# Edge-list loading and the engine schedule of the first block of `stage_project`

A Trainium2 kernel in raw Bass, reviewed for correctness before it was run.

## The reference

~~~python
import numpy as np
import jax
import jax.numpy as jnp
def _softmax(x, axis=-1):
    return jax.nn.softmax(x, axis=axis)
def _gelu(x):
    return jax.nn.gelu(x, approximate=True)
def _silu(x):
    return jax.nn.silu(x)
def _sigmoid(x):
    return jax.nn.sigmoid(x)
def _layernorm(x, axis=-1, eps=1e-05):
    m = jnp.mean(x, axis=axis, keepdims=True)
    v = jnp.var(x, axis=axis, keepdims=True)
    return (x - m) / jnp.sqrt(v + eps)
def _scatter_add(tgt, idx, src, axis=0):
    return tgt.at[idx].add(src)
def _segment_sum(src, seg, n):
    return jax.ops.segment_sum(src, seg, n)
kernel_name = 'mk_gps_d1_gnn_r16_fa4546'
def setup_inputs(seed: int=0):
    np.random.seed(seed)
    _w = jnp.asarray
    def _rec_inputs():
        import jax
        import jax.numpy as jnp
        _gk = jax.random.key(seed)
        x = -0.0003713 + 1 * jax.random.normal(jax.random.fold_in(_gk, 1), (3125, 256), jnp.float32)
        _s = jax.random.randint(jax.random.fold_in(_gk, 2), (50000,), 0, 3125, jnp.int32)
        _d = jax.random.randint(jax.random.fold_in(_gk, 3), (50000,), 0, 3125, jnp.int32)
        _loop = jnp.arange(3125, dtype=jnp.int32)
        src = jnp.concatenate([_s, _d, _loop])
        dst = jnp.concatenate([_d, _s, _loop])
        _o = jnp.argsort(dst, stable=True)
        src = src[_o]
        dst = dst[_o]
        return (x, src, dst)
    x, src, dst = _rec_inputs()
    def _L0_gnn_setup():
        import jax, jax.numpy as jnp
        import numpy as np
        N, F, H, D = (3125, 256, 4, 64)
        E = 50000
        LN_EPS = 1e-05
        def _layernorm(x, g, b):
            mu = jnp.mean(x, axis=-1, keepdims=True)
            var = jnp.mean(jnp.square(x - mu), axis=-1, keepdims=True)
            return (x - mu) * jax.lax.rsqrt(var + LN_EPS) * g + b
        key = jax.random.key(seed)
        ks = jax.random.split(key, 12)
        s = 1.0 / np.sqrt(F)
        return {'feat': jax.random.normal(ks[0], (N, F), dtype=jnp.float32), 'src': jax.random.randint(ks[1], (E,), 0, N, dtype=jnp.int32), 'dst': jax.random.randint(ks[2], (E,), 0, N, dtype=jnp.int32), 'Wq': jax.random.uniform(ks[3], (F, H * D), jnp.float32, -s, s), 'Wk': jax.random.uniform(ks[4], (F, H * D), jnp.float32, -s, s), 'Wv': jax.random.uniform(ks[5], (F, H * D), jnp.float32, -s, s), 'ln_g': jnp.ones((F,), jnp.float32), 'ln_b': jnp.zeros((F,), jnp.float32), 'W1': jax.random.uniform(ks[6], (F, 4 * F), jnp.float32, -s, s), 'b1': jnp.zeros((4 * F,), jnp.float32), 'alpha': jnp.full((4 * F,), 0.25, jnp.float32), 'W2': jax.random.uniform(ks[7], (4 * F, F), jnp.float32, -s / 2.0, s / 2.0), 'b2': jnp.zeros((F,), jnp.float32)}
    _L0_gnn_all = _L0_gnn_setup()
    _L0_gnn_in = {k: v for k, v in _L0_gnn_all.items() if k in ('Wq', 'Wk', 'Wv', 'ln_g', 'ln_b', 'W1', 'b1', 'alpha', 'W2', 'b2')}
    del _L0_gnn_all
    def _L0_mix_setup():
        import jax, jax.numpy as jnp
        import numpy as np
        A, Bc, Cc = (0.5, 1.0, 1.0)
        H = 8
        EPS = 1e-12
        def _normalize(t):
            n = jnp.linalg.norm(t, axis=-1, keepdims=True)
            return t / jnp.maximum(n, EPS)
        key = jax.random.key(seed)
        ks = jax.random.split(key, 5)
        B, N, C = (8, 128, 256)
        D = C // H
        x = jax.random.normal(ks[0], (B, N, C), dtype=jnp.float32)
        Wqkv = jax.random.normal(ks[1], (3 * H * D, C), dtype=jnp.float32) * 0.02
        bqkv = jnp.zeros((3 * H * D,), dtype=jnp.float32)
        Wproj = jax.random.normal(ks[2], (C, H * D), dtype=jnp.float32) * 0.02
        bproj = jnp.zeros((C,), dtype=jnp.float32)
        temperature = jnp.ones((1, H, 1, 1), dtype=jnp.float32)
        return {'x': x, 'Wqkv': Wqkv, 'bqkv': bqkv, 'Wproj': Wproj, 'bproj': bproj, 'temperature': temperature}
    _L0_mix_all = _L0_mix_setup()
    _L0_mix_in = {k: v for k, v in _L0_mix_all.items() if k in ('Wqkv', 'bqkv', 'Wproj', 'bproj', 'temperature')}
    del _L0_mix_all
    def _L0_ffn_setup():
        import jax, jax.numpy as jnp
        import numpy as np
        TOP_K = 2
        LN_EPS = 1e-05
        key = jax.random.key(seed)
        ks = jax.random.split(key, 8)
        B, S, D, E, H = (16, 1024, 256, 8, 1024)
        x = jax.random.normal(ks[0], (B, S, D), dtype=jnp.float32)
        Wr = jax.random.normal(ks[1], (D, E), dtype=jnp.float32) * 0.1
        br = jnp.zeros((E,), dtype=jnp.float32)
        ln_g = jnp.ones((E, D), dtype=jnp.float32)
        ln_b = jnp.zeros((E, D), dtype=jnp.float32)
        W1 = jax.random.normal(ks[2], (E, D, H), dtype=jnp.float32) * (1.0 / np.sqrt(D))
        b1 = jnp.zeros((E, H), dtype=jnp.float32)
        W2 = jax.random.normal(ks[3], (E, H, D), dtype=jnp.float32) * (1.0 / np.sqrt(H))
        b2 = jnp.zeros((E, D), dtype=jnp.float32)
        return {'x': x, 'Wr': Wr, 'br': br, 'ln_g': ln_g, 'ln_b': ln_b, 'W1': W1, 'b1': b1, 'W2': W2, 'b2': b2}
    _L0_ffn_all = _L0_ffn_setup()
    _L0_ffn_in = {k: v for k, v in _L0_ffn_all.items() if k in ('Wr', 'br', 'ln_g', 'ln_b', 'W1', 'b1', 'W2', 'b2')}
    del _L0_ffn_all
    return {'x': x, 'src': src, 'dst': dst, 'L0_gnn_Wq': _L0_gnn_in['Wq'], 'L0_gnn_Wk': _L0_gnn_in['Wk'], 'L0_gnn_Wv': _L0_gnn_in['Wv'], 'L0_gnn_ln_g': _L0_gnn_in['ln_g'], 'L0_gnn_ln_b': _L0_gnn_in['ln_b'], 'L0_gnn_W1': _L0_gnn_in['W1'], 'L0_gnn_b1': _L0_gnn_in['b1'], 'L0_gnn_alpha': _L0_gnn_in['alpha'], 'L0_gnn_W2': _L0_gnn_in['W2'], 'L0_gnn_b2': _L0_gnn_in['b2'], 'L0_mix_Wqkv': _L0_mix_in['Wqkv'], 'L0_mix_bqkv': _L0_mix_in['bqkv'], 'L0_mix_Wproj': _L0_mix_in['Wproj'], 'L0_mix_bproj': _L0_mix_in['bproj'], 'L0_mix_temperature': _L0_mix_in['temperature'], 'L0_ffn_Wr': _L0_ffn_in['Wr'], 'L0_ffn_br': _L0_ffn_in['br'], 'L0_ffn_ln_g': _L0_ffn_in['ln_g'], 'L0_ffn_ln_b': _L0_ffn_in['ln_b'], 'L0_ffn_W1': _L0_ffn_in['W1'], 'L0_ffn_b1': _L0_ffn_in['b1'], 'L0_ffn_W2': _L0_ffn_in['W2'], 'L0_ffn_b2': _L0_ffn_in['b2']}
def reference(x, src, dst, L0_gnn_Wq, L0_gnn_Wk, L0_gnn_Wv, L0_gnn_ln_g, L0_gnn_ln_b, L0_gnn_W1, L0_gnn_b1, L0_gnn_alpha, L0_gnn_W2, L0_gnn_b2, L0_mix_Wqkv, L0_mix_bqkv, L0_mix_Wproj, L0_mix_bproj, L0_mix_temperature, L0_ffn_Wr, L0_ffn_br, L0_ffn_ln_g, L0_ffn_ln_b, L0_ffn_W1, L0_ffn_b1, L0_ffn_W2, L0_ffn_b2):
    import jax
    import jax.numpy as jnp
    def _L0_gnn_ref(feat, src, dst, Wq, Wk, Wv, ln_g, ln_b, W1, b1, alpha, W2, b2):
        import jax, jax.numpy as jnp
        import numpy as np
        N, F, H, D = (3125, 256, 4, 64)
        E = 50000
        LN_EPS = 1e-05
        def _layernorm(x, g, b):
            mu = jnp.mean(x, axis=-1, keepdims=True)
            var = jnp.mean(jnp.square(x - mu), axis=-1, keepdims=True)
            return (x - mu) * jax.lax.rsqrt(var + LN_EPS) * g + b
        feat_c = jax.lax.stop_gradient(feat)
        q = (feat @ Wq).reshape(N, H, D)
        k = (feat_c @ Wk).reshape(N, H, D)
        v = (feat_c @ Wv).reshape(N, H, D)
        e = jnp.einsum('ehd,ehd->eh', k[src], q[dst]) / jnp.sqrt(jnp.float32(H * D))
        emax = jax.ops.segment_max(e, dst, num_segments=N)
        ex = jnp.exp(e - emax[dst])
        denom = jax.ops.segment_sum(ex, dst, num_segments=N)
        a = ex / denom[dst]
        m = v[src] * a[..., None]
        ft2 = jax.ops.segment_sum(m, dst, num_segments=N).reshape(N, F)
        rst = ft2 + feat
        rst = _layernorm(rst, ln_g, ln_b)
        h = rst @ W1 + b1
        h = jnp.where(h > 0, h, alpha * h)
        ffn = h @ W2 + b2
        rst = _layernorm(rst + ffn, ln_g, ln_b)
        return rst
    def _L0_mix_ref(x, Wqkv, bqkv, Wproj, bproj, temperature):
        import jax, jax.numpy as jnp
        import numpy as np
        A, Bc, Cc = (0.5, 1.0, 1.0)
        H = 8
        EPS = 1e-12
        def _normalize(t):
            n = jnp.linalg.norm(t, axis=-1, keepdims=True)
            return t / jnp.maximum(n, EPS)
        B, N, C = x.shape
        D = C // H
        scale = float(D) ** 0.25
        qkv = (x @ Wqkv.T + bqkv).reshape(B, N, 3, H, D)
        qkv = jnp.transpose(qkv, (2, 0, 3, 1, 4))
        q, k, v = (qkv[0], qkv[1], qkv[2])
        q = q * scale
        v1 = jnp.concatenate([jnp.ones((B, H, N, 1), dtype=v.dtype), v], axis=-1)
        qn = _normalize(q) * (scale * temperature)
        kn = _normalize(k) * scale
        vN = v1 / N
        kv_mod = jnp.einsum('bhni,bhnj,bhne->bhije', kn, kn, vN)
        kv = jnp.einsum('bhnd,bhne->bhde', kn, vN)
        vsum = jnp.sum(vN, axis=-2)[:, :, None, :]
        y = A * jnp.einsum('bhni,bhnj,bhije->bhne', qn, qn, kv_mod) + scale ** 2 * Bc * jnp.einsum('bhnd,bhde->bhne', qn, kv) + scale ** 4 * Cc * vsum
        y_norm, y = (y[..., :1], y[..., 1:])
        y = y / y_norm
        out = jnp.transpose(y, (0, 2, 1, 3)).reshape(B, N, H * D)
        return out @ Wproj.T + bproj
    def _L0_ffn_ref(x, Wr, br, ln_g, ln_b, W1, b1, W2, b2):
        import jax, jax.numpy as jnp
        import numpy as np
        TOP_K = 2
        LN_EPS = 1e-05
        B, S, D = x.shape
        N = B * S
        xt = x.reshape(N, D)
        logits = xt @ Wr + br
        probs = jax.nn.softmax(logits, axis=-1)
        top_p, top_idx = jax.lax.top_k(probs, TOP_K)
        weights = top_p / top_p.sum(axis=-1, keepdims=True)
        mu = xt.mean(axis=-1, keepdims=True)
        var = ((xt - mu) ** 2).mean(axis=-1, keepdims=True)
        xn = (xt - mu) * jax.lax.rsqrt(var + LN_EPS)
        xe = xn[None, :, :] * ln_g[:, None, :] + ln_b[:, None, :]
        h = jax.nn.gelu(jnp.einsum('end,edh->enh', xe, W1) + b1[:, None, :], approximate=False)
        y = jnp.einsum('enh,ehd->end', h, W2) + b2[:, None, :]
        y_tok = jnp.transpose(y, (1, 0, 2))
        sel = jnp.take_along_axis(y_tok, top_idx[:, :, None], axis=1)
        out = (weights[:, :, None] * sel).sum(axis=1)
        return out.reshape(B, S, D)
    xn = _layernorm(x, axis=-1)
    x = x + _L0_gnn_ref(xn, src, dst, L0_gnn_Wq, L0_gnn_Wk, L0_gnn_Wv, L0_gnn_ln_g, L0_gnn_ln_b, L0_gnn_W1, L0_gnn_b1, L0_gnn_alpha, L0_gnn_W2, L0_gnn_b2) + _L0_mix_ref(xn[None], L0_mix_Wqkv, L0_mix_bqkv, L0_mix_Wproj, L0_mix_bproj, L0_mix_temperature)[0]
    x = x + _L0_ffn_ref(_layernorm(x, axis=-1)[None], L0_ffn_Wr, L0_ffn_br, L0_ffn_ln_g, L0_ffn_ln_b, L0_ffn_W1, L0_ffn_b1, L0_ffn_W2, L0_ffn_b2)[0]
    return x
_drawn_inputs = setup_inputs
def setup_inputs(seed=0):
    import zlib
    import numpy as np
    out = dict(_drawn_inputs(seed))
    spreads = {'L0_gnn_ln_g': (1.0, 0.2),
     'L0_gnn_ln_b': (0.0, 0.1),
     'L0_gnn_b1': (0.0, 0.283),
     'L0_gnn_alpha': (0.25, 0.6),
     'L0_gnn_b2': (0.0, 0.1),
     'L0_mix_bqkv': (0.0, 0.308),
     'L0_mix_bproj': (0.0, 0.1),
     'L0_mix_temperature': (1.0, 0.6),
     'L0_ffn_br': (0.0, 0.1),
     'L0_ffn_ln_g': (1.0, 0.2),
     'L0_ffn_ln_b': (0.0, 0.315),
     'L0_ffn_b1': (0.0, 0.313),
     'L0_ffn_b2': (0.0, 0.1)}
    factors = {'L0_gnn_Wq': 3.249, 'L0_gnn_Wk': 3.223, 'L0_mix_Wqkv': 32.173}
    for name, (base, spread) in spreads.items():
        noise = np.random.default_rng([zlib.crc32(name.encode()), seed]).standard_normal(out[name].shape)
        drawn = base * np.exp(spread * noise) if base else spread * noise
        out[name] = jnp.asarray(drawn.astype(out[name].dtype))
    for name, factor in factors.items():
        out[name] = (out[name] * factor).astype(out[name].dtype)
    return out
~~~

## The kernel before

This version passed the check below.

Parts that the change does not touch are left out, as marked.

~~~python
from contextlib import ExitStack
import numpy as np
import concourse.bass as bass
from concourse import mybir
F32 = mybir.dt.float32
BF16 = mybir.dt.bfloat16
I32 = mybir.dt.int32
ALU = mybir.AluOpType
ACT = mybir.ActivationFunctionType
AX = mybir.AxisListType
ds = bass.ds
N = 3125
F = 256
FC = F // 128
TP = 125
NT = N // TP
U = 5
HG = 4
DG = F // HG
HM = 8
DM = F // HM
NPAIR = DM * (DM - 1) // 2
PB = 124
NPB = NPAIR // PB
V1 = DM + 1
EDGES = 2 * 50000 + N
EJ = 4
GE = EJ * 128
N_GROUPS = -(-EDGES // GE)
G_PAD = 208
E_PAD = G_PAD * GE
ET_PAD = G_PAD * EJ
N_STEPS = N_GROUPS + NT - 1
K_RING, V_RING = 8, 16
CHUNKS = 32
CE = E_PAD // CHUNKS
SLOTS = N_STEPS // NT
HW = HM // 2 * V1
NEX = 8
HID = 4 * F
HB = HID // 128
MT = 256
NMT = (2 * N + NEX * (MT - 1)) // MT
ROWS = NMT * MT
RW = F + 2
BIG = 1e30
EPS = 1e-5
SCALE = float(DM) ** 0.25
MIX_BLOCKS = ((2, 3, 4), (5, 0, 1))
PAD_DST = 4000
class Shared:
    pass
class Order:
    def __init__(self, eng, sem, base=0):
        self.eng, self.sem, self.base, self.n = eng, sem, base, 0
    def __call__(self, ins):
        ins.then_inc(self.sem, 1)
        self.n += 1
        self.eng.wait_ge(self.sem, self.base + self.n)
def bcast(ap, *shape):
    return ap.broadcast_to(list(shape))
def over_tiles(eng, body, n=NT, unroll=U):
# ... lines 63 to 77 left out
class Memory:
# ... lines 79 to 83 left out
    def __exit__(self, *e):
        self.stack.__exit__(*e)
        for sem in self.held:
            self.nc.gpsimd.sem_clear(sem)
            self.nc.release_semaphore(sem)
    def sb(self, name, shape, dt=F32):
        return self.stack.enter_context(self.nc.sbuf_tensor(name, list(shape), dt))
    def ps(self, name, shape, dt=F32):
        return self.stack.enter_context(self.nc.psum_tensor(name, list(shape), dt))
    def sem(self, name):
        self.held.append(self.nc.alloc_semaphore(name))
        return self.held[-1]
    def gather_sems(self, name, n):
        return [self.nc.alloc_semaphore(f"{name}{i}") for i in range(n)]
    def sems(self, name, n):
        return [self.sem(f"{name}{i}") for i in range(n)]
    def block(self):
        return self.stack.enter_context(self.nc.Block())
def finish_stats(dve, order, st, mean, var, tmp):
    m_even, m_odd, q_even, q_odd = (st[:, :, i] for i in (1, 4, 2, 5))
    order(dve.tensor_tensor(tmp[:, 0, :], m_even, m_odd, ALU.add))
# ... lines 105 to 107 left out
    order(dve.tensor_tensor(tmp[:, 3, :], q_even, q_odd, ALU.add))
    order(dve.tensor_scalar(tmp[:, 4, :], tmp[:, 3, :], 1.0 / F, EPS, ALU.mult, ALU.add))
    return dve.scalar_tensor_tensor(var[:, :], tmp[:, 2, :], 0.25, tmp[:, 4, :], ALU.mult, ALU.add)
def stage_project(nc, a, t, m):
    wqk = m.sb("wqk", [128, FC, 2 * F])
    mean, rstd = m.sb("mean", [TP, NT]), m.sb("rstd", [TP, NT])
    with Memory(nc) as s:
        wst = s.sb("wst", [128, 6, F])
        wpst = s.sb("wpst", [128, FC, F])
        edge_i = s.sb("edge_i", [G_PAD // 2, 2, 2, GE], I32)
        edge_f = s.sb("edge_f", [G_PAD // 2, 2, 2, GE])
        st, var = s.sb("st", [TP, NT, 6]), s.sb("var", [TP, NT])
        std, tmp = s.sb("std", [TP, NT]), s.sb("tmp", [TP, 5, NT])
        first_dst = s.sb("first_dst", [1, N_GROUPS])
        win_end = s.sb("win_end", [NT, 1])
        win_id = s.sb("win_id", [NT, 1])
        count = s.sb("count", [1, N_STEPS])
        before = s.sb("before", [NT, N_GROUPS])
        last_group = s.sb("last_group", [NT, 3])
        passed = s.sb("passed", [NT, N_STEPS])
        count_w = s.sb("count_w", [NT, N_STEPS])
        row = s.sb("row", [1, 3, N_STEPS])
        tp = [s.ps(f"tp{i}", [128, 512]) for i in range(4)]
        first_ps = s.ps("first_ps", [NT, N_GROUPS])
        step_ps = s.ps("step_ps", [1, N_STEPS])
        group_ps = s.ps("group_ps", [1, N_GROUPS])
        x_in, w_in, c_in, pad_in = s.sems("x_in", U), s.sem("w_in"), s.sem("c_in"), s.sem("pad_in")
        edge_in = s.sem("edge_in")
        memsets, edge_float, turned, drained = s.sem("memsets"), s.sem("edge_float"), s.sem("turned"), s.sem("drained")
        stats_done = s.sem("stats_done0")
        dve_order, var_ready, std_ready = s.sem("dve_order"), s.sem("var_ready"), s.sem("std_ready")
        first_row, firsts, before_ready, passed_ready, steps_ready = (
            s.sem(x) for x in ("first_row", "firsts", "before_ready", "passed_ready", "steps_ready"))
        banks = []
        for kind in range(2):
            for half in range(2):
                banks.append(("edge", kind, half))
        for k in range(FC):
            for third in range(2):
                banks.append(("mix", k, third))
        for k in range(FC):
            banks.append(("proj", k, 0))
        block = s.block()
        @block.sync
        def _(sp):
            for kind, (pad, given) in enumerate(((t.dst_pad, a["dst"]), (t.src_pad, a["src"]))):
                sp.dma_start(pad[1:1 + EDGES].rearrange("(p c) -> p c", p=TP),
                             given.rearrange("(p c) -> p c", p=TP)).then_inc(pad_in, 16)
                sp.dma_start(pad[0:1].rearrange("(p c) -> p c", p=1),
                             a["c_head"][kind:kind + 1, :]).then_inc(pad_in, 16)
                sp.dma_start(pad[1 + EDGES:].rearrange("(p c) -> p c", p=1),
                             a["c_tail"][kind:kind + 1, :]).then_inc(pad_in, 16)
            for name, ap in (("c_ident", t.ident), ("c_identb", t.identb), ("c_win_node", t.win_node),
                             ("c_win_end", win_end), ("c_win_id", win_id), ("c_count", count)):
                sp.dma_start(ap[:, :], a[name]).then_inc(c_in, 16)
            sp.dma_start(count_w[:, :], a["c_count"][0, :].partition_broadcast(NT)).then_inc(c_in, 16)
            sp.wait_ge(pad_in, 6 * 16)
            for kind, pad in enumerate((t.dst_pad, t.src_pad)):
                sp.dma_start(edge_i[:, kind, :, :],
                             pad[1:1 + E_PAD].rearrange("(h g c) -> g h c", h=2, c=GE)).then_inc(edge_in, 16)
        @block.gpsimd
        def _(pool):
            pool.memset(t.ones[:, :], 1.0).then_inc(memsets, 1)
            pool.memset(t.late_bias[:, 2 * F:3 * F], 0.0)
        @block.scalar
        def _(act):
            for part in range(U):
                at = slice(part * U, (part + 1) * U)
                act.dma_start(t.x_all[:, at, :], a["x"].rearrange("(t p) f -> p t f", p=TP)[:, at, :]).then_inc(x_in[part], 16)
            act.dma_start(wst[:, :, :], a["L0_mix_Wqkv"].rearrange("(o p) f -> p o f", p=128)).then_inc(w_in, 16)
            act.dma_start(wpst[:, :, :], a["L0_mix_Wproj"].rearrange("(o p) f -> p o f", p=128)).then_inc(w_in, 16)
            for to, name in ((wqk[:, :, 0:F], "L0_gnn_Wq"), (wqk[:, :, F:2 * F], "L0_gnn_Wk"),
                             (t.w_late[:, :, 2 * F:3 * F], "L0_gnn_Wv")):
                act.dma_start(to, a[name].rearrange("(k p) n -> p k n", p=128)).then_inc(w_in, 16)
            act.dma_start(t.late_bias[:, 0:2 * F], a["L0_mix_bqkv"][F:3 * F].partition_broadcast(TP)).then_inc(w_in, 16)
            act.dma_start(t.late_bias[:, 3 * F:4 * F], a["L0_mix_bqkv"][0:F].partition_broadcast(TP)).then_inc(w_in, 16)
            act.wait_ge(var_ready, 1)
            act.activation(std[:, :], var[:, :], ACT.Sqrt).then_inc(std_ready, 1)
            act.wait_ge(w_in, 7 * 16)
        @block.tensor
        def _(pe):
            pe.wait_ge(c_in, 7 * 16)
            for i, (what, b, c) in enumerate(banks):
                if i >= 4:
                    pe.wait_ge(drained, i - 3)
                if what == "edge":
                    pe.wait_ge(edge_float, 1 + b)
                    for j in range(EJ):
                        last = pe.transpose(tp[i % 4][:, j * 104:(j + 1) * 104],
                                            edge_f[:, b, c, j * 128:(j + 1) * 128], t.ident[0:104, 0:104])
                elif what == "mix":
                    pe.wait_ge(w_in, 7 * 16)
                    for j, o in enumerate(MIX_BLOCKS[c]):
                        last = pe.transpose(tp[i % 4][:, j * 128:(j + 1) * 128],
                                            wst[:, o, b * 128:(b + 1) * 128], t.ident[:, :])
                else:
                    for j in range(2):
                        last = pe.transpose(tp[i % 4][:, j * 128:(j + 1) * 128],
                                            wpst[:, j, b * 128:(b + 1) * 128], t.ident[:, :])
                last.then_inc(turned, 1)
            pe.wait_ge(memsets, 1)
            pe.wait_ge(first_row, 1)
            pe.matmul(first_ps[:, :], t.ones[0:1, 0:NT], first_dst[:, :], start=True, stop=True).then_inc(firsts, 1)
            pe.wait_ge(before_ready, 1)
            pe.matmul(group_ps[:, :], t.ones[0:NT, 0:1], before[:, :], start=True, stop=True)
            pe.wait_ge(passed_ready, 1)
            pe.matmul(step_ps[:, :], t.ones[0:NT, 0:1], passed[:, :], start=True, stop=True).then_inc(steps_ready, 1)
        @block.vector
        def _(dve):
            order = Order(dve, dve_order)
            for part in range(U):
                dve.wait_ge(x_in[part], 16)
                for u in range(part * U, (part + 1) * U):
                    dve.bn_stats(st[:, u, :], t.x_all[:, u, :]).then_inc(stats_done, 1)
            dve.wait_ge(edge_in, 32)
            for kind in range(2):
                dve.tensor_copy(edge_f[:, kind, :, :], edge_i[:, kind, :, :]).then_inc(edge_float, 1)
            for i, (what, b, c) in enumerate(banks):
                dve.wait_ge(turned, i + 1)
                if what == "edge":
                    to = (t.dst_all, t.src_all)[b][:, c * 104:(c + 1) * 104, :]
                    src = tp[i % 4][:, 0:EJ * 104].rearrange("p (j g) -> p g j", j=EJ)
                elif what == "mix" and c == 0:
                    to, src = t.w_late[:, b, 0:384], tp[i % 4][:, 0:384]
                elif what == "mix":
                    dve.tensor_copy(t.w_late[:, b, 384:512], tp[i % 4][:, 0:128])
                    to, src = t.w_late[:, b, 3 * F:4 * F], tp[i % 4][:, 128:384]
                else:
                    to, src = t.wproj[:, b, :], tp[i % 4][:, 0:F]
                dve.tensor_copy(to, src).then_inc(drained, 1)
            dve.wait_ge(drained, len(banks))
            dve.wait_ge(stats_done, NT)
            finish_stats(dve, order, st, mean, var, tmp).then_inc(var_ready, 1)
            dve.tensor_copy(first_dst[:, :], t.dst_all[0:1, 0:N_GROUPS, 0]).then_inc(first_row, 1)
            dve.wait_ge(firsts, 1)
            order(dve.tensor_scalar(before[:, :], first_ps[:, :], win_end[:, :], None, ALU.is_lt))
            dve.sem_inc(before_ready, 1)
            order(dve.tensor_reduce(last_group[:, 0:1], before[:, :], AX.X, ALU.add))
            order(dve.tensor_scalar(last_group[:, 1:2], last_group[:, 0:1], -1.0, 0.0, ALU.add, ALU.max))
            order(dve.tensor_tensor(last_group[:, 2:3], last_group[:, 1:2], win_id[:, :], ALU.add))
            order(dve.tensor_scalar(passed[:, :], count_w[:, :], last_group[:, 2:3], None, ALU.is_gt))
            dve.sem_inc(passed_ready, 1)
            dve.wait_ge(steps_ready, 1)
            order(dve.tensor_copy(row[:, 0, :], step_ps[:, :]))
            order(dve.tensor_tensor(row[:, 1, :], count[:, :], row[:, 0, :], ALU.subtract))
            order(dve.tensor_copy(t.step_w[:, :], row[:, 0, :]))
            order(dve.tensor_copy(t.step_g[:, :], row[:, 1, :]))
            order(dve.tensor_scalar(row[:, 2, 0:N_GROUPS], group_ps[:, :], -1.0, float(NT + 1),
                                    ALU.mult, ALU.add))
            order(dve.tensor_tensor(row[:, 2, 0:N_GROUPS], row[:, 2, 0:N_GROUPS], count[:, 0:N_GROUPS], ALU.add))
            for need, size in ((t.need_k, K_RING), (t.need_v, V_RING)):
                dve.memset(need[:, 0:size], 0)
                dve.tensor_copy(need[:, size:], row[:, 2, 1:N_GROUPS - size + 1])
            dve.wait_ge(std_ready, 1)
            order(dve.reciprocal(rstd[:, :], std[:, :]))
    t.k_rows = Gather(m, "k", t.k_tab, K_RING)
    with Memory(nc) as s:
        xn_t = [s.sb(f"xn_t{j}", [TP, F]) for j in range(U)]
        xnT, again = ([s.sb(f"{name}{j}", [128, FC * TP]) for j in range(U)] for name in ("xnT", "xnT_again"))
        k_t = [s.sb(f"k_t{j}", [TP, F]) for j in range(U)]
        rest = [s.sb(f"rest{j}", [TP, F]) for j in range(U)]
        turn_ps = [s.ps(f"turn_ps{i}", [128, FC, TP]) for i in range(2)]
        proj_ps = [s.ps(f"proj_ps{j}", [TP, 512]) for j in range(U)]
        xn_ready, turned, xnT_ready, k_made, k_ready, q_made, hi_ready, rest_ready, mid_ready, q3_ready = (
            s.sem(x) for x in ("xn_ready", "turned", "xnT_ready", "k_made", "k_ready", "q_made", "hi_ready", "rest_ready",
                               "mid_ready", "q3_ready"))
        xnT_out, k_out, xnT_in = (s.sems(x, U) for x in ("xnT_out", "k_out", "xnT_again_in"))
        xn_out = s.gather_sems("xn_out", U)
        block = s.block()
        @block.sync
        def _(sp):
            def body(u, j, i, last):
                sp.wait_ge(k_ready, u + 1)
                sp.dma_start(t.k_tab[ds(u * TP, TP), :], k_t[j][:, :]).then_inc(k_out[j], 16)
            def reload(u, j, i, last):
                wait(sp, q_made, u - U + 1)
                sp.dma_start(again[j][:, :], t.xnT[:, u, :]).then_inc(xnT_in[j], 16)
            over_tiles(sp, body)
            for j in range(U):
                for out in (xnT_out, k_out):
                    sp.wait_ge(out[j], 16 * (NT // U))
# ... lines 289 to 304 left out
        def _(dve):
# ... lines 306 to 315 left out
            def second(u, j):
                dve.wait_ge(hi_ready, u + 1)
                wait(dve, mid_ready, u - U + 1)
                dve.tensor_tensor(rest[j][:, :], proj_ps[j][:, 0:F], t.q3[:, u, 0:F], ALU.subtract).then_inc(rest_ready, 1)
            def split(u, j, i, last):
                if not last:
                    second(u + 1, (j + 1) % U)
                dve.wait_ge(mid_ready, u + 1)
                dve.tensor_tensor(t.q3[:, u, 2 * F:3 * F], rest[j][:, :], t.q3[:, u, F:2 * F], ALU.subtract).then_inc(q3_ready, 1)
            normalise(0, 0, 0)
            normalise(1, 1, 0)
# ... lines 327 to 330 left out
        def _(act):
# ... lines 332 to 341 left out
            def body(u, j, i, last):
                if within(u + 2, NT):
                    first_part(u + 2, (j + 2) % U)
                act.wait_ge(rest_ready, u + 1)
                act.activation(t.q3[:, u, F:2 * F], rest[j][:, :], ACT.Copy).then_inc(mid_ready, 1)
            over_tiles(act, turn_out)
            for u in range(2):
# ... lines 349 to 378 left out
class Unit:
    def __init__(self, s, name, arrived, src, grow, factor):
        self.arrived, self.src, self.grow, self.factor = arrived, src, grow, factor
        self.sq = [s.sb(f"{name}_sq{j}", [TP, F]) for j in range(2)]
# ... lines 383 to 388 left out
        (self.order, self.squared, self.rooted, self.scaled, self.rounded, self.rest_ready, self.middle, self.split,
         self.turned, self.ready) = (s.sem(f"{name}_{x}") for x in (
             "order", "squared", "rooted", "scaled", "rounded", "rest_ready", "middle", "split", "turned", "ready"))
    def heads(self, ap):
        return ap.rearrange("p (h d) -> p h d", h=HM)
    def dve_square(self, dve, u, j, i):
        self.arrived(dve, u, j, i)
        dve.tensor_tensor(self.sq[j][:, :], self.src(j), self.src(j), ALU.mult).then_inc(self.order, 1)
    def dve_sum(self, dve, u, j):
        dve.wait_ge(self.order, u * 4 + 1)
# ... lines 399 to 423 left out
    def act_middle(self, act, u, j):
        act.wait_ge(self.rest_ready, u + 1)
        act.activation(self.parts[j][:, :, 1, :], self.heads(self.rest[j][:, :]), ACT.Copy).then_inc(self.middle, 1)
    def dve_last(self, dve, u, j):
        dve.wait_ge(self.middle, u + 1)
        dve.tensor_tensor(self.parts[j][:, :, 2, :], self.heads(self.rest[j][:, :]), self.parts[j][:, :, 1, :],
                          ALU.subtract).then_inc(self.split, 1)
    def pe_turn(self, pe, u, j, identb):
        pe.wait_ge(self.split, u + 1)
        wait(pe, self.ready, u)
# ... lines 434 to 451 left out
class Gather:
    def __init__(self, m, name, table, size):
# ... lines 454 to 457 left out
        self.landed_slot = m.gather_sems(f"{name}_landed_slot", size)
    def place(self, pool, t, half, i):
        size = self.size // 2
        for slot in range(half * size, (half + 1) * size):
            wait(pool, self.landed_slot[slot], i * 16 * EJ)
        pool.sem_inc(self.carrier, 1)
        pool.tensor_copy(self.idx[half][:, :, :], t.src_all[:, ds(i * self.size + half * size, size), :]).then_inc(self.idx_ready, 1)
    def fetch(self, pool, slot, i):
        half, at = divmod(slot, self.size // 2)
        pool.wait_ge(self.idx_ready, i * 2 + half + 1)
        pool.sem_inc(self.carrier, 1)
        for j in range(EJ):
# ... lines 470 to 472 left out
    def land(self, pool, slot, i):
        pool.wait_ge(self.landed_slot[slot], (i + 1) * 16 * EJ)
        pool.sem_inc(self.landed, 1)
    def first(self, pool, t):
        for half in range(2):
            self.place(pool, t, half, 0)
        for slot in range(self.size):
# ... lines 480 to 482 left out
            if slot == self.size // 2 + 1:
                self.place(pool, t, 0, 1)
    def rest(self, pool, t, needed, steps_done):
        size = self.size
        rounds, left = divmod(N_GROUPS, size)
# ... lines 488 to 503 left out
def stage_scores_and_sums(nc, a, t):
    x = t.mix
    with Memory(nc) as s:
# ... lines 507 to 537 left out
        def _(sp):
# ... lines 539 to 543 left out
            for ap, src in ((x.pair3, a["c_pair3"]), (x.pair4, a["c_pair4"]),
                            (x.q_factor, a["L0_mix_temperature"][0, :, 0, 0].partition_broadcast(TP)),
                            (x.proj_bias, a["L0_mix_bproj"].partition_broadcast(TP))):
                sp.dma_start(ap[:, :], src).then_inc(c_in, 16)
            sp.dma_start(x.pairT[:, :, :], a["c_pairT"]).then_inc(c_in, 16)
            def store(u, j):
                sp.wait_ge(late_read, u * 2 + 2)
# ... lines 551 to 567 left out
        def _(dve):
# ... lines 569 to 627 left out
            for j in range(2):
                dve.memset(v1[j][:, :, 0:1], 1.0 / N)
            dve.wait_ge(c_in, 5 * 16)
            dve.tensor_scalar(x.q_factor[:, :], x.q_factor[:, :], SCALE * SCALE, None, ALU.mult).then_inc(cleared, 1)
            dve.sem_inc(dve_order, 1)
# ... lines 633 to 649 left out
        def _(act):
# ... lines 651 to 658 left out
            def spread_rows(n, c, i):
# ... lines 660 to 662 left out
                act.sem_inc(a_carrier, 1)
                act.activation(away[:, :], dst_row[c % 2][:, :], ACT.Square, bias=t.win_node[:, ds(w, 1)]).then_inc(away_ready, 1)
                wait(act, q_ready, n - 1)
                act.wait_ge(away_ready, n + 1)
# ... lines 667 to 692 left out
        def _(pe):
# ... lines 694 to 719 left out
            def body(u, j, k, n, c, i):
# ... lines 721 to 726 left out
                if tile and k < HM:
                    pe.matmul(f_ps[:, :], k_.turned_parts[j][:, k, 0:TP], x.pair3[:, :], start=True, stop=True).then_inc(f_ready, 1)
                if within(n + 1, N_STEPS):
                    q_of_edges(n + 1, c + 1)
# ... lines 731 to 742 left out
                if k == 7 and within(u + 1, NT):
                    k_.pe_turn(pe, u + 1, 1 - j, t.identb).then_inc(k_.turned, 1)
            for u in range(2):
                for kind in range(2):
                    late(u, u, 0, kind)
            q_of_edges(0, 0)
            k_.pe_turn(pe, 0, 0, t.identb).then_inc(k_.turned, 1)
            over_slots(pe, body)
def stage_edge_softmax(nc, a, t):
    NB = HG * ET_PAD // 104
    NR = NB // 4
    NTP = 3
    x = t.mix
    with Memory(nc) as s:
# ... lines 757 to 782 left out
        def _(sp):
            for h in range(HG):
                at = slice(h * CHUNKS, (h + 1) * CHUNKS)
                for first, col, width in ((1, 1, CE), (0, 0, 1), (CE + 1, CE + 1, 1)):
                    src = t.dst_pad[0:E_PAD] if first == 0 else t.dst_pad[1:1 + E_PAD] if first == 1 else t.dst_pad[2:2 + E_PAD]
                    src = src.rearrange("(k c) -> k c", c=CE)
                    src = src if first == 1 else src[:, 0:1] if first == 0 else src[:, CE - 1:CE]
                    sp.dma_start(dst[at, col:col + width], src, allow_slow_non_contiguous=True).then_inc(dst_in, 16)
            per = NB // HG
            at = [slice(h * CHUNKS, (h + 1) * CHUNKS) for h in range(HG)]
            for h in range(HG):
                sp.wait_ge(drained, (h + 1) * NR // HG)
                sp.dma_start(t.e_dram[h].rearrange("(b t p) -> t b p", t=104, p=128), eT[:, h * per:(h + 1) * per, :]).then_inc(e_out[h], 16)
            for h in range(HG):
                sp.wait_ge(e_out[h], 16)
                sp.dma_start(e[at[h], :], t.e_dram[h].rearrange("(k c) -> k c", c=CE)).then_inc(e_in, 16)
            sp.wait_ge(e_in, HG * 16)
            sp.dma_start(t.iota_n[:, :], a["c_iota"][0, :].partition_broadcast(128)).then_inc(late_in, 16)
            sp.wait_ge(exp_ready, 1)
            for h in range(HG):
# ... lines 803 to 808 left out
        def _(pe):
            for r in range(NR):
                if r >= NTP:
                    pe.wait_ge(drained, r - NTP + 1)
                for i in range(4):
                    b = 4 * r + i
# ... lines 815 to 835 left out
            pe.transpose(start_ps[:, 0:1], carry[:, 0, 0:128], t.ident[0:1, 0:1])
            pe.transpose(start_ps[:, 1:2], carry[:, 1, 1:129], t.ident[0:1, 0:1]).then_inc(start_ready, 1)
            for r in range(NR):
                pe.wait_ge(ex_in[r * HG // NR], 16)
                pe.wait_ge(drained, NR + r - NTP + 1)
                for i in range(4):
                    mm = pe.transpose(tp[r % NTP][:, i * 104:(i + 1) * 104], eT[:, 4 * r + i, :], t.ident[0:104, 0:104])
                mm.then_inc(turned, 1)
        @block.scalar
        def _(act):
            act.preload_act_table(ACT.Exp)
            for r in range(NR):
                act.wait_ge(turned, r + 1)
                act.activation(eT[:, 4 * r:4 * r + 4, :], tp[r % NTP][0:104, :].rearrange("t (b p) -> t b p", b=4),
                               ACT.Copy).then_inc(drained, 1)
            act.wait_ge(less_max, 1)
            act.activation(run[:, :], run[:, :], ACT.Exp, scale=1.0 / float(F) ** 0.5).then_inc(exp_ready, 1)
            for r in range(NR):
                act.wait_ge(turned, NR + r + 1)
                act.activation(t.e_flat[:, 4 * r * 104:(4 * r + 4) * 104], tp[r % NTP][:, 0:416], ACT.Copy).then_inc(drained, 1)
        @block.vector
        def _(dve):
# ... lines 858 to 895 left out
def stage_aggregate_and_mix(nc, a, t):
    FD = F + HG
# ... lines 898 to 1114 left out
def stage_graph_ffn(nc, a, t):
    with Memory(nc) as s:
# ... lines 1117 to 1138 left out
        STATS = range(4)
# ... lines 1140 to 1155 left out
        def _(sp):
            def load_xn(sem, at):
                sp.dma_start(t.xn_all[:, at, :], t.xn_dram.rearrange("(t p) f -> p t f", p=TP)[:, at, :]).then_inc(sem, 16)
            sp.dma_start(cols_in[0:HB, :], a["L0_gnn_b1"].rearrange("(b p) -> b p", p=128)).then_inc(small_in, 16)
            sp.dma_start(cols_in[HB:2 * HB, :], a["L0_gnn_alpha"].rearrange("(b p) -> b p", p=128)).then_inc(small_in, 16)
            load_xn(xn_first, slice(0, U))
            for ap, name in ((gamma, "L0_gnn_ln_g"), (beta, "L0_gnn_ln_b"), (b2, "L0_gnn_b2"), (br, "L0_ffn_br")):
                sp.dma_start(ap[:, :], a[name].partition_broadcast(TP)).then_inc(small_in, 16)
            for ap, src in ((w1, a["L0_gnn_W1"].rearrange("(k p) n -> p k n", p=128)),
                            (w2, a["L0_gnn_W2"].rearrange("(k p) n -> p k n", p=128)),
                            (wr, a["L0_ffn_Wr"].rearrange("(k p) n -> p k n", p=128))):
                sp.dma_start(ap[:, :, :], src).then_inc(w_in, 16)
            load_xn(xn_rest, slice(U, NT))
            sp.wait_ge(zeros_ready, 1)
# ... lines 1170 to 1178 left out
        def _(dve):
            def count(b, tile, src, ready):
                u, j, _ = tile
                dve.wait_ge(ready, u + 1)
                dve.bn_stats(st[b][j][:, :], src).then_inc(counted[b], 1)
            def join(b, tile):
                u, j, _ = tile
                dve.wait_ge(counted[b], u + 1)
                dve.sem_inc(carrier, 1)
                dve.bn_aggr(mv[b][j][:, :], st[b][j][:, :]).then_inc(var_ready[b], 1)
            def invert(b, tile):
                u, j, _ = tile
                dve.wait_ge(std_ready[b], u + 1)
                dve.reciprocal(rstd[b][j][:, :], std[b][j][:, :]).then_inc(rstd_ready[b], 1)
            def body(at):
# ... lines 1194 to 1268 left out
                if join_x:
                    u, j, _ = join_x
                    dve.wait_ge(x_ready, u + 1)
                    dve.sem_inc(carrier, 1)
                    dve.bn_stats(st[2][j][:, :], t.x_all[:, u, :]).then_inc(counted[2], 1)
                if residual:
                    u, j, i = residual
# ... lines 1276 to 1286 left out
                if residual:
                    join(0, residual)
            dve.wait_ge(small_in, 6 * 16)
            dve.memset(eps[:, :], EPS)
            dve.wait_ge(cols_turned, 1)
# ... lines 1292 to 1295 left out
        def _(act):
            act.preload_act_table(ACT.Sqrt)
            def root(b, tile):
                if tile:
                    u, j, _ = tile
                    act.wait_ge(var_ready[b], u + 1)
                    act.activation(std[b][j][:, :], mv[b][j][:, 1:2], ACT.Sqrt, bias=eps[:, :]).then_inc(std_ready[b], 1)
            def body(at):
# ... lines 1304 to 1331 left out
        def _(pe):
            pe.wait_ge(small_in, 6 * 16)
            pe.transpose(z_ps[:, 0, 0:2 * HB], cols_in[:, :], t.ident[0:2 * HB, 0:2 * HB]).then_inc(cols_turned, 1)
            pe.wait_ge(cols_ready, 1)
            pe.wait_ge(w_in, 3 * 16)
# ... lines 1337 to 1375 left out
def stage_experts(nc, a, t, out):
    with Memory(nc) as m:
# ... lines 1378 to 1385 left out
        def load_second(sp, ex, par):
            sp.dma_start(w2[par][:, :, :], a["L0_ffn_W2"].rearrange("e (b p) n -> e p b n", p=128)[ex]).then_inc(w2_in[par], 16)
            sp.dma_start(b2[par][:, :], a["L0_ffn_b2"][ex].partition_broadcast(128)).then_inc(b2_in[par], 16)
        with Memory(nc) as s:
            before = s.sb("e_before", [TP, NEX * NEX])
# ... lines 1391 to 1420 left out
            def _(sp):
                for ap, name in ((before, "c_before"), (keep, "c_keep")):
                    sp.dma_start(ap[:, :], a[name][0, :].partition_broadcast(TP)).then_inc(c_in, 16)
                sp.dma_start(tri[:, :], a["c_tri"]).then_inc(c_in, 16)
                sp.dma_start(tile_at[:, :], a["c_tile_at"]).then_inc(c_in, 16)
                sp.dma_start(node[:, :], a["c_win_node"]).then_inc(c_in, 16)
                lo = NEX * HB
                sp.dma_start(tab_in[0:lo, :], a["L0_ffn_b1"].rearrange("e (b p) -> (e b) p", p=128)).then_inc(c_in, 16)
                sp.dma_start(tab_in[lo:lo + NEX * FC, :], a["L0_ffn_ln_g"].rearrange("e (k p) -> (e k) p", p=128)).then_inc(c_in, 16)
                sp.dma_start(tab_in[lo + NEX * FC:, :], a["L0_ffn_ln_b"].rearrange("e (k p) -> (e k) p", p=128)).then_inc(c_in, 16)
                sp.dma_start(t.x_sum[1:1 + N, :].rearrange("(t p) f -> p t f", p=TP), t.x_all[:, :, :]).then_inc(sum_out, 16)
                sp.wait_ge(tiles_known, 1)
# ... lines 1433 to 1439 left out
            def _(pe):
                pe.wait_ge(c_in, 8 * 16)
                rows_ = NEX * HB + 2 * NEX * FC
                pe.transpose(tab_ps[:, 0:rows_], tab_in[:, :], t.ident[0:rows_, 0:rows_]).then_inc(tab_turned, 1)
                pe.wait_ge(picked, 1)
                flat = pick[:, 2, :, :].rearrange("p t e -> p (t e)")
# ... lines 1446 to 1454 left out
            def _(dve):
                order = Order(dve, dve_order)
                L = t.logits
# ... lines 1458 to 1460 left out
                order(dve.tensor_tensor(same[:, :, :, :], other, mine, ALU.is_equal))
                dve.wait_ge(c_in, 8 * 16)
                flat = lambda x: x[:, :, :, :].rearrange("p t i j -> p t (i j)")
                order(dve.tensor_tensor(flat(same), flat(same), bcast(before[:, :].unsqueeze(1), TP, NT, NEX * NEX), ALU.mult))
# ... lines 1465 to 1532 left out
        with Memory(nc) as s:
# ... lines 1534 to 1589 left out
            def _(pool):
                def body(n, par, i, last):
                    pool.wait_ge(to_ready, n + 1)
                    pool.wait_ge(y_weighted, n * 2 + 2)
                    for half in range(2):
# ... lines 1595 to 1599 left out
                        pool.indirect_dma_start(out=t.x_sum, out_offset=bass.IndirectOffsetOnAxis(ap=to[par][:, half:half + 1], axis=0),
                                                in_=yw[par][:, half, :], in_offset=None, compute_op=ALU.add).then_inc(y_out[par], 16)
                over_experts(pool, body)
            @block.vector
# ... lines 1604 to 1655 left out
            def _(pe):
# ... lines 1657 to 1674 left out
                def body(n, par, i, last):
# ... lines 1676 to 1681 left out
                    for b in range(HB):
                        if b % 2 == 0:
                            pe.wait_ge(h_read, (n + 1) * (HB // 2) + b // 2 + 1)
                        for half in range(2):
                            mm = pe.matmul(y_ps[:, half, 0:F], hT[par][:, b, half * 128:(half + 1) * 128], w2[par][:, b, :],
                                           start=(b == 0), stop=(b == HB - 1))
                    mm.then_inc(y_ready, 1)
                for n in range(2):
                    turn(n, n, 0)
                hidden(0, 0, 0)
                over_experts(pe, body)
def mix_memory(m):
    x = Shared()
    x.pair3 = m.sb("pair3", [3 * DM, NPAIR], BF16)
    x.pair4 = m.sb("pair4", [128, NPAIR])
    x.pairT = m.sb("pairT", [PB, NPB, DM])
    x.g_acc = m.sb("g_acc", [PB, HM, NPB, V1])
    x.slv_acc = m.sb("slv_acc", [128, 3, 2, HW])
    x.coef = m.sb("coef", [128, 2, 2, HW])
    x.k_factor, x.q_factor = m.sb("k_factor", [TP, HM]), m.sb("q_factor", [TP, HM])
    x.proj_bias = m.sb("proj_bias", [TP, F])
    return x
def build(nc, a, out):
    def dram(name, shape, dt=F32):
        return nc.dram_tensor(name, shape, dt, kind="Internal").ap()
    t = Shared()
    t.k_tab, t.v_tab = dram("k_tab", (N, F)), dram("v_tab", (N, F))
    t.mix_q, t.xn_dram = dram("mix_q", (N, F)), dram("xn_dram", (N, F))
    t.dst_pad, t.src_pad = dram("dst_pad", (E_PAD + 2,), I32), dram("src_pad", (E_PAD + 2,), I32)
    t.e_dram, t.ex_dram = dram("e_dram", (HG, E_PAD)), dram("ex_dram", (HG, E_PAD))
    t.x_rows = dram("x_rows", (ROWS, RW))
    t.x_sum = dram("x_sum", (1 + N + 128, F))
    with Memory(nc) as m:
        x_buf = m.sb("x_buf", [128, NT, F])
        t.x_all, t.xnT = x_buf[0:TP, :, :], x_buf[:, :, 0:FC * TP]
        xn_buf = m.sb("xn_buf", [128, NT, F])
        t.xn_all = xn_buf[0:TP, :, :]
        t.x_buf, t.xn_buf = x_buf, xn_buf
        t.w_late = xn_buf[:, 0:4 * FC, :].rearrange("p (k b) f -> p k (b f)", k=FC)
        t.late_bias = xn_buf[0:TP, 4 * FC:4 * FC + 4, :].rearrange("p b f -> p (b f)")
        t.late = xn_buf[:, 4 * FC + 4:, :]
        t.ident, t.identb = m.sb("ident", [128, 128]), m.sb("identb", [128, 128], BF16)
        t.ones = m.sb("ones", [128, 128])
        t.wproj = m.sb("wproj", [128, FC, F])
        t.logits = m.sb("logits", [TP, NT, NEX])
        with Memory(nc) as e:
            t.win_node = e.sb("win_node", [TP, NT])
            t.dst_all = e.sb("dst_all", [128, G_PAD, EJ])
            t.src_all = e.sb("src_all", [128, G_PAD, EJ], I32)
            t.step_g = e.sb("step_g", [1, N_STEPS], I32)
            t.step_w = e.sb("step_w", [1, N_STEPS], I32)
            t.need_k = e.sb("need_k", [1, N_GROUPS], I32)
            t.need_v = e.sb("need_v", [1, N_GROUPS], I32)
            t.e_all = e.sb("e_all", [128, HG, ET_PAD])
            t.e_flat = t.e_all[:, :, :].rearrange("p h t -> p (h t)")
            t.mix = mix_memory(e)
# ... lines 1738 to 1748 left out
_INS = ["x", "src", "dst", "L0_gnn_Wq", "L0_gnn_Wk", "L0_gnn_Wv", "L0_gnn_ln_g", "L0_gnn_ln_b", "L0_gnn_W1", "L0_gnn_b1",
# ... lines 1750 to 1777 left out
def kernel(**inputs):
# ... lines 1779 to 1783 left out
    aps = {name: nc.dram_tensor(name, x.shape, mybir.dt.from_np(x.dtype), kind="ExternalInput").ap() for name, x in arrays.items()}
    out = nc.dram_tensor("out", (N, F), F32, kind="ExternalOutput").ap()
# ... lines 1786 to 1789 left out
~~~

## The change

The change shortens the start of the kernel. Edge lists go straight from the inputs into `edge_i`, with the padding taken from `c_tail`, instead of being written to padded DRAM copies and read back; `src_pad` disappears and `dst_pad` is still filled for the later softmax stage. Only the identity matrix gates the first transposes, and the other small constants move to their own semaphore. The vector engine now does the edge work first, computes the step tables between slices of the layernorm statistics, and drains the weight transposes last, while the tensor engine runs the step-table matmuls after the four edge banks.

~~~diff
--- before.py
+++ after.py
@@ -28,8 +28,9 @@
 GE = EJ * 128
 N_GROUPS = -(-EDGES // GE)
 G_PAD = 208
 E_PAD = G_PAD * GE
+HALF = G_PAD // 2
 ET_PAD = G_PAD * EJ
 N_STEPS = N_GROUPS + NT - 1
 K_RING, V_RING = 8, 16
 CHUNKS = 32
@@ -131,9 +132,9 @@
         first_ps = s.ps("first_ps", [NT, N_GROUPS])
         step_ps = s.ps("step_ps", [1, N_STEPS])
         group_ps = s.ps("group_ps", [1, N_GROUPS])
         x_in, w_in, c_in, pad_in = s.sems("x_in", U), s.sem("w_in"), s.sem("c_in"), s.sem("pad_in")
-        edge_in = s.sem("edge_in")
+        edge_in, small_in = s.sem("edge_in"), s.sem("small_in")
         memsets, edge_float, turned, drained = s.sem("memsets"), s.sem("edge_float"), s.sem("turned"), s.sem("drained")
         stats_done = s.sem("stats_done0")
         dve_order, var_ready, std_ready = s.sem("dve_order"), s.sem("var_ready"), s.sem("std_ready")
         first_row, firsts, before_ready, passed_ready, steps_ready = (
@@ -149,23 +150,31 @@
             banks.append(("proj", k, 0))
         block = s.block()
         @block.sync
         def _(sp):
-            for kind, (pad, given) in enumerate(((t.dst_pad, a["dst"]), (t.src_pad, a["src"]))):
-                sp.dma_start(pad[1:1 + EDGES].rearrange("(p c) -> p c", p=TP),
-                             given.rearrange("(p c) -> p c", p=TP)).then_inc(pad_in, 16)
-                sp.dma_start(pad[0:1].rearrange("(p c) -> p c", p=1),
-                             a["c_head"][kind:kind + 1, :]).then_inc(pad_in, 16)
-                sp.dma_start(pad[1 + EDGES:].rearrange("(p c) -> p c", p=1),
-                             a["c_tail"][kind:kind + 1, :]).then_inc(pad_in, 16)
-            for name, ap in (("c_ident", t.ident), ("c_identb", t.identb), ("c_win_node", t.win_node),
+            full, part = divmod(EDGES - HALF * GE, GE)
+            for kind, name in enumerate(("dst", "src")):
+                for half, groups in ((0, HALF), (1, full)):
+                    first = half * HALF * GE
+                    sp.dma_start(edge_i[0:groups, kind, half, :], a[name][first:first + groups * GE].rearrange("(g c) -> g c", c=GE)
+                                 ).then_inc(edge_in, 16)
+                sp.dma_start(edge_i[full:full + 1, kind, 1, 0:part], a[name][EDGES - part:].rearrange("(p c) -> p c", p=1)
+                             ).then_inc(edge_in, 16)
+                if kind == 0:
+                    sp.dma_start(t.ident[:, :], a["c_ident"]).then_inc(c_in, 16)
+            rest = GE - part
+            sp.dma_start(edge_i[full:full + 1, :, 1, part:], a["c_tail"][:, 0:rest].rearrange("k (g c) -> g k c", g=1)
+                         ).then_inc(edge_in, 16)
+            sp.dma_start(edge_i[full + 1:, :, 1, :], a["c_tail"][:, rest:-1].rearrange("k (g c) -> g k c", c=GE)).then_inc(edge_in, 16)
+            for name, ap in (("c_identb", t.identb), ("c_win_node", t.win_node),
                              ("c_win_end", win_end), ("c_win_id", win_id), ("c_count", count)):
-                sp.dma_start(ap[:, :], a[name]).then_inc(c_in, 16)
-            sp.dma_start(count_w[:, :], a["c_count"][0, :].partition_broadcast(NT)).then_inc(c_in, 16)
-            sp.wait_ge(pad_in, 6 * 16)
-            for kind, pad in enumerate((t.dst_pad, t.src_pad)):
-                sp.dma_start(edge_i[:, kind, :, :],
-                             pad[1:1 + E_PAD].rearrange("(h g c) -> g h c", h=2, c=GE)).then_inc(edge_in, 16)
+                sp.dma_start(ap[:, :], a[name]).then_inc(small_in, 16)
+            sp.dma_start(count_w[:, :], a["c_count"][0, :].partition_broadcast(NT)).then_inc(small_in, 16)
+            sp.dma_start(t.dst_pad[1:1 + EDGES].rearrange("(p c) -> p c", p=TP),
+                         a["dst"].rearrange("(p c) -> p c", p=TP)).then_inc(pad_in, 16)
+            sp.dma_start(t.dst_pad[0:1].rearrange("(p c) -> p c", p=1), a["c_head"][0:1, :]).then_inc(pad_in, 16)
+            sp.dma_start(t.dst_pad[1 + EDGES:].rearrange("(p c) -> p c", p=1), a["c_tail"][0:1, :]).then_inc(pad_in, 16)
+            sp.wait_ge(pad_in, 3 * 16)
         @block.gpsimd
         def _(pool):
             pool.memset(t.ones[:, :], 1.0).then_inc(memsets, 1)
             pool.memset(t.late_bias[:, 2 * F:3 * F], 0.0)
@@ -185,10 +194,20 @@
             act.activation(std[:, :], var[:, :], ACT.Sqrt).then_inc(std_ready, 1)
             act.wait_ge(w_in, 7 * 16)
         @block.tensor
         def _(pe):
-            pe.wait_ge(c_in, 7 * 16)
+            def places():
+                pe.wait_ge(memsets, 1)
+                pe.wait_ge(first_row, 1)
+                pe.matmul(first_ps[:, :], t.ones[0:1, 0:NT], first_dst[:, :], start=True, stop=True).then_inc(firsts, 1)
+                pe.wait_ge(before_ready, 1)
+                pe.matmul(group_ps[:, :], t.ones[0:NT, 0:1], before[:, :], start=True, stop=True)
+                pe.wait_ge(passed_ready, 1)
+                pe.matmul(step_ps[:, :], t.ones[0:NT, 0:1], passed[:, :], start=True, stop=True).then_inc(steps_ready, 1)
+            pe.wait_ge(c_in, 16)
             for i, (what, b, c) in enumerate(banks):
+                if i == 4:
+                    places()
                 if i >= 4:
                     pe.wait_ge(drained, i - 3)
                 if what == "edge":
                     pe.wait_ge(edge_float, 1 + b)
@@ -204,26 +223,17 @@
                     for j in range(2):
                         last = pe.transpose(tp[i % 4][:, j * 128:(j + 1) * 128],
                                             wpst[:, j, b * 128:(b + 1) * 128], t.ident[:, :])
                 last.then_inc(turned, 1)
-            pe.wait_ge(memsets, 1)
-            pe.wait_ge(first_row, 1)
-            pe.matmul(first_ps[:, :], t.ones[0:1, 0:NT], first_dst[:, :], start=True, stop=True).then_inc(firsts, 1)
-            pe.wait_ge(before_ready, 1)
-            pe.matmul(group_ps[:, :], t.ones[0:NT, 0:1], before[:, :], start=True, stop=True)
-            pe.wait_ge(passed_ready, 1)
-            pe.matmul(step_ps[:, :], t.ones[0:NT, 0:1], passed[:, :], start=True, stop=True).then_inc(steps_ready, 1)
         @block.vector
         def _(dve):
             order = Order(dve, dve_order)
-            for part in range(U):
+            def stats(part):
                 dve.wait_ge(x_in[part], 16)
                 for u in range(part * U, (part + 1) * U):
                     dve.bn_stats(st[:, u, :], t.x_all[:, u, :]).then_inc(stats_done, 1)
-            dve.wait_ge(edge_in, 32)
-            for kind in range(2):
-                dve.tensor_copy(edge_f[:, kind, :, :], edge_i[:, kind, :, :]).then_inc(edge_float, 1)
-            for i, (what, b, c) in enumerate(banks):
+            def drain(i):
+                what, b, c = banks[i]
                 dve.wait_ge(turned, i + 1)
                 if what == "edge":
                     to = (t.dst_all, t.src_all)[b][:, c * 104:(c + 1) * 104, :]
                     src = tp[i % 4][:, 0:EJ * 104].rearrange("p (j g) -> p g j", j=EJ)
@@ -234,20 +244,28 @@
                     to, src = t.w_late[:, b, 3 * F:4 * F], tp[i % 4][:, 128:384]
                 else:
                     to, src = t.wproj[:, b, :], tp[i % 4][:, 0:F]
                 dve.tensor_copy(to, src).then_inc(drained, 1)
-            dve.wait_ge(drained, len(banks))
-            dve.wait_ge(stats_done, NT)
-            finish_stats(dve, order, st, mean, var, tmp).then_inc(var_ready, 1)
+            dve.wait_ge(edge_in, 8 * 16)
+            for kind in range(2):
+                dve.tensor_copy(edge_f[:, kind, :, :], edge_i[:, kind, :, :]).then_inc(edge_float, 1)
+            stats(0)
+            for i in range(4):
+                drain(i)
+            dve.wait_ge(drained, 4)
             dve.tensor_copy(first_dst[:, :], t.dst_all[0:1, 0:N_GROUPS, 0]).then_inc(first_row, 1)
+            stats(1)
+            dve.wait_ge(small_in, 6 * 16)
             dve.wait_ge(firsts, 1)
             order(dve.tensor_scalar(before[:, :], first_ps[:, :], win_end[:, :], None, ALU.is_lt))
             dve.sem_inc(before_ready, 1)
             order(dve.tensor_reduce(last_group[:, 0:1], before[:, :], AX.X, ALU.add))
             order(dve.tensor_scalar(last_group[:, 1:2], last_group[:, 0:1], -1.0, 0.0, ALU.add, ALU.max))
             order(dve.tensor_tensor(last_group[:, 2:3], last_group[:, 1:2], win_id[:, :], ALU.add))
             order(dve.tensor_scalar(passed[:, :], count_w[:, :], last_group[:, 2:3], None, ALU.is_gt))
             dve.sem_inc(passed_ready, 1)
+            stats(2)
+            stats(3)
             dve.wait_ge(steps_ready, 1)
             order(dve.tensor_copy(row[:, 0, :], step_ps[:, :]))
             order(dve.tensor_tensor(row[:, 1, :], count[:, :], row[:, 0, :], ALU.subtract))
             order(dve.tensor_copy(t.step_w[:, :], row[:, 0, :]))
@@ -257,8 +275,13 @@
             order(dve.tensor_tensor(row[:, 2, 0:N_GROUPS], row[:, 2, 0:N_GROUPS], count[:, 0:N_GROUPS], ALU.add))
             for need, size in ((t.need_k, K_RING), (t.need_v, V_RING)):
                 dve.memset(need[:, 0:size], 0)
                 dve.tensor_copy(need[:, size:], row[:, 2, 1:N_GROUPS - size + 1])
+            stats(4)
+            dve.wait_ge(stats_done, NT)
+            finish_stats(dve, order, st, mean, var, tmp).then_inc(var_ready, 1)
+            for i in range(4, len(banks)):
+                drain(i)
             dve.wait_ge(std_ready, 1)
             order(dve.reciprocal(rstd[:, :], std[:, :]))
     t.k_rows = Gather(m, "k", t.k_tab, K_RING)
     with Memory(nc) as s:
@@ -1706,9 +1729,9 @@
         return nc.dram_tensor(name, shape, dt, kind="Internal").ap()
     t = Shared()
     t.k_tab, t.v_tab = dram("k_tab", (N, F)), dram("v_tab", (N, F))
     t.mix_q, t.xn_dram = dram("mix_q", (N, F)), dram("xn_dram", (N, F))
-    t.dst_pad, t.src_pad = dram("dst_pad", (E_PAD + 2,), I32), dram("src_pad", (E_PAD + 2,), I32)
+    t.dst_pad = dram("dst_pad", (E_PAD + 2,), I32)
     t.e_dram, t.ex_dram = dram("e_dram", (HG, E_PAD)), dram("ex_dram", (HG, E_PAD))
     t.x_rows = dram("x_rows", (ROWS, RW))
     t.x_sum = dram("x_sum", (1 + N + 128, F))
     with Memory(nc) as m:
~~~

## The check

The check is the build for the chip, then a run in the instruction-level simulator with its race detector on. The run must end, and the outputs must be finite and agree with the reference within bounds. The ways it can end:

A. it passes
B. a data race: two accesses to the same memory (SBUF, PSUM or DRAM) that nothing orders, a PSUM bank conflict among them
C. a semaphore race: a wait that different increments can meet, or an increment or clear that is not ordered with a wait and can change what the wait sees
D. deadlock or hang: instructions wait on each other for ever, whether the build finds the cycle, the simulator stops, or the run times out
E. NaN or inf turns up in an output or on the way
F. wrong values: finite, but they differ from the reference by more than the check allows
G. a read of memory that was never written or still holds another tile's data, or an access out of bounds
H. the build refuses the kernel: no space, an operand or instruction that the hardware rules do not allow, or a check of the builder such as low-precision accumulation
I. the chip stops the program with an error

## The review, before the run

Numbers used: EDGES = 103125, GE = 512, HALF = 104 and HALF·GE = 53248. `divmod(49877, 512)` gives `full` = 97 and `part` = 213, so `rest` = 299.

**Coverage of `edge_i`.** Half 0 fills partitions 0–103. Half 1 fills 0–96 from edges 53248–102911, and partition 97 columns 0–212 from the last 213 edges. `c_tail[:, 0:299]` fills partition 97 columns 213–511 for both kinds. The old copy into `pad[1 + EDGES:]` fixes the `c_tail` width at 3372, so `rest:-1` holds 3072 = 6·512 elements for partitions 98–103. Every element that `tensor_copy(edge_f…)` reads is written once. Group 201 column 213 is edge 103125, which is `c_tail[0]`, as in the old layout. Destination and source shapes agree: [1,2,299] and [6,2,512].

The partition-97 tail write interleaves by stride with the kind-1 remainder write, but no byte is shared. The existing unordered loads of `wqk[:, :, 0:F]` and `wqk[:, :, F:2 * F]` interleave the same way and passed.

**DMA semaphores.**
- `edge_in`: 3 DMAs per kind plus 2 make 8, and DVE waits for `8 * 16`.
- `c_in`: one DMA, for `t.ident`, and PE waits for 16. PE's transposes need no other constant.
- `small_in`: 5 + 1 DMAs, and DVE waits for `6 * 16` before it reads `win_end`, `win_id`, `count` or `count_w`. `identb` and `win_node` are used only in later blocks, behind the same wait and the block's end.
- `pad_in`: 3 DMAs, and SP waits for `3 * 16`. `dst_pad` is complete before the softmax stage.

**PE against DVE.** There are 4 edge, 4 mix and 2 proj banks. PE transposes banks 0–3, then `places()` waits for `first_row`. DVE raises that after drains 0–3 and `dve.wait_ge(drained, 4)`, without needing bank 4. `before_ready` and `passed_ready` come from DVE before it waits for `steps_ready`. PE then fills banks 4–7, needing `drained` of 1 to 4, already reached. Banks 8 and 9 need 5 and 6, which `drain(4)` and `drain(5)` supply. No cycle. ACT issues all its loads before waiting for `var_ready`, and DVE raises `var_ready` before the late drains.

**PSUM.** The four `tp` tensors are full 2 KiB banks. DVE reads `step_ps` and `group_ps` while PE transposes into `tp`, so the banks differ. `group_ps` is written only after the ordered read of `first_ps` finished, and DVE works in SBUF until `steps_ready`. A `tp` bank is rewritten only after its `drained` count.

**Same-engine order.** `first_dst` reads `dst_all` behind `drained` ≥ 4. `finish_stats` follows `stats_done` = 25, five per call of `stats`. `Order` counts in program order, so moving the calls keeps its targets consistent.

**End of block.** `drained` reaches 10, but the highest wait is now 6. The unobserved increments precede `order(dve.reciprocal(...))` on the same in-order engine, which is waited for before the block ends and `sem_clear` runs. The old code already relied on a later DVE increment covering an earlier copy: the first copy of a `mix` bank with c = 1 has no increment, yet PE overwrites that bank. The unsignalled `need` copies were also covered by the reciprocal's wait.

**SBUF reuse.** `edge_f`, `wst` and `wpst` are last read by transposes whose `turned` counts DVE waits for, up to 10. The next allocation over them is safe.

**Numerics.** The arithmetic and its operands are unchanged. Step tables and statistics only run at other times.

**Build.** No shown line still uses `src_pad`, and one more semaphore is negligible. Least trust goes to the negative stop in `a["c_tail"][:, rest:-1]`: no other access pattern shown uses one, and it must resolve to 3371. A wrong resolution would break the `c=GE` split or the shape match at build. Next is the covering of the last drains before the clear.

A 89%, B 2%, C 3%, D 1%, E 0.5%, F 1%, G 0.5%, H 2.5%, I 0.5%

Forecast: A

## The result

The version passed the check.

## Which parts matter

Each of these was run through the same check:

- the change without its part at lines 189 to 214 (from `pe.wait_ge(c_in, 7 * 16)`) of the kernel before: deadlocked ("DeadlockException: Deadlock detected! / simulate(): machine quiescent with 16 timeline(s) still parked — deadlock: /   core 0 I-160: parked on SemWait { wait: SyncWait { sync_type: semaphore, id: 112, ant_name: Some("turned"), wait_mode: sem_ge_imm, wait_value: Some(1), wait_reg: None }, receive_overhead_ns: 7 }")
- the change without its part at lines 238 to 250 (from `dve.wait_ge(drained, len(banks))`) of the kernel before: deadlocked ("DeadlockException: Deadlock detected! / simulate(): machine quiescent with 38 timeline(s) still parked — deadlock: /   core 0 I-101: parked on DeviceAcquire { device: Engine { engine: PE, component: WAIT_STAGE }, role: OTHER, parts: DeviceParts { mask: 65535, mode: 0 } }")

## Why

The version passed. The two runs with a part left out show that neither PE's part nor this DVE part can be left out while the rest of the change stays.

**PE's first wait and `c_in`.** SP now gives `c_in` one increment of 16, from the `t.ident` load, and the other six small loads count on `small_in`. PE waits with `pe.wait_ge(c_in, 16)`. With the PE part left out, PE opens with `pe.wait_ge(c_in, 7 * 16)`, before any transpose, while `c_in` can reach only 16. DVE's casts and `stats(0)` come before `drain(0)`, which waits for `turned` at 1. So DVE waits for PE, and PE waits for 96 counts that go elsewhere. The tool names the `turned` wait for value 1. PE's park at `c_in` is read from the code.

**Where `places()` stands.** By reading, its position matters too. PE waits for `drained` at 5 before bank 8, and `drain(4)` gives that only after DVE has passed `dve.wait_ge(firsts, 1)` and `dve.wait_ge(steps_ready, 1)`. With `if i == 4`, PE raises `firsts` and `steps_ready` before that wait. With the matmuls after the loop, PE would wait at bank 8 for DVE and DVE at `firsts` for PE. That alone was not run; by the code, the first run stops at `c_in` before it gets there.

**The split of the drains.** DVE runs `drain(0)` to `drain(3)`, then the step tables, then `drain(4)` to `drain(9)`. With the part at lines 238 to 250 left out, `stats` and `drain` are defined, but the `edge_in` wait, the casts and the first four drains are gone. DVE's first instruction is then `dve.wait_ge(drained, len(banks))`, for 10 counts, while only its own later drains, six of them and all behind that wait, could raise any. PE also waits for `edge_float`, which nothing raises. This run deadlocked, and the printed line shows an instruction held at PE's wait stage, which fits.

**`first_dst` after the drains.** `dve.wait_ge(drained, 4)` makes the copies into `t.dst_all` complete before DVE reads them. The Trainium skill's page on VectorE performance modes says the pipeline drain does not make a same-engine read after write safe, so dropping this line would leave that read ordered by no semaphore (not run).

**Coverage of `edge_i`.** Half 1 has 97 full groups, 213 edges in partition 97, 299 tail values beside them, and six tail groups in partitions 98–103. `[:, rest:-1]` holds 3072 = 6·512 values. Eight DMAs meet `dve.wait_ge(edge_in, 8 * 16)`. With a tail load missing, that wait could not be met; with the count lowered to match, the cast would read unwritten bytes (not run).

**Small constants.** Six loads meet `dve.wait_ge(small_in, 6 * 16)`, which stands before the first use of `win_end`, `win_id`, `count` or `count_w`.

**PSUM.** `group_ps` is written after `before_ready`, when DVE has finished reading `first_ps`. From then until `steps_ready` DVE works in SBUF, and afterwards PE writes only the `tp` banks, behind `drained`. This holds however the three small tensors are placed.

**Not settled.** No run isolates the new edge loads, the `small_in` wait, the position of `places()` or the late `finish_stats`. Their correctness rests on the pass and on the counts above.

## On a chip

The pass does not show whether the new order is faster on a chip; no timing is shown. By the code, the `need` copies and the first copy of each `mix` bank with c = 1 have no increment of their own, and where PE overwrites such a `mix` bank in this block, it relies on a later DVE completion covering that copy. The old code relied on the same, and nothing shown measures it on a chip.

## The review in hindsight

The forecast was right. The deciding step was the trace of PE against DVE: banks 4–7 need `drained` of 1 to 4, "already reached", and banks 8 and 9 need 5 and 6, "which `drain(4)` and `drain(5)` supply". Together with `places()` ahead of bank 4, that rules out the cycle. The count of `c_in` as "one DMA, for `t.ident`, and PE waits for 16" is the other half, and by the code the first run with a part left out stops on exactly that count.

The place it trusted least, the negative stop in `a["c_tail"][:, rest:-1]`, was worked out to 3072 values, and the version built and passed. The runs with a part left out did not touch it. No real flaw stands out.

## What to carry to other kernels

When loads move from one semaphore to another, recount every wait on the old one in the same edit: in the run without PE's part, by the code, a wait for 112 on a semaphore that can reach only 16 deadlocked the kernel. When an engine's program is reordered, walk both engines' waits in code order, and check that no wait stands ahead of the only instructions that can raise it, on its own engine included. Changes to two engines' order that depend on each other have to land together; each of the two parts left out here ended in a deadlock.
